# A change to a kernel

A Trainium2 kernel in raw Bass. Each change is traced through the code before it is run; then its result is given, and at the end why.

## The inputs

From the reference program:

~~~python
kernel_name = 'mk_seq_preln_d1_jaxref_r8_34bab7'
~~~

The reference program's inputs, by name, type and shape:

~~~text
L0_attn_x: float32 [2, 2048, 128]
L0_attn_in_W: float32 [128, 128]
L0_attn_in_b: float32 [128]
L0_attn_log_dt: float32 [128]
L0_attn_C: float32 [128, 32, 2]
L0_attn_log_A_real: float32 [128, 32]
L0_attn_A_imag: float32 [128, 32]
L0_attn_D_skip: float32 [128]
L0_attn_glu_W: float32 [256, 128]
L0_attn_glu_b: float32 [256]
L0_attn_out_W: float32 [128, 128]
L0_attn_out_b: float32 [128]
L0_ffn_router_w: float32 [128, 14]
L0_ffn_rms_w: float32 [14, 128]
L0_ffn_w1: float32 [14, 128, 256]
L0_ffn_w2: float32 [14, 256, 128]
L0_ffn_rms_w_s: float32 [2, 128]
L0_ffn_w1_s: float32 [2, 128, 256]
L0_ffn_w2_s: float32 [2, 256, 128]
~~~

## The kernel

This version passes the check below. Parts that the changes do not touch are left out, as marked.

~~~python
from contextlib import ExitStack
import numpy as np
import concourse.bass as bass
from concourse import mybir
F32 = mybir.dt.float32
U32 = mybir.dt.uint32
ALU = mybir.AluOpType
ACT = mybir.ActivationFunctionType
AX = mybir.AxisListType
P = 128
LN_EPS = 1e-5
RMS_EPS = 1.1920929e-07
PI = float(np.pi)
MAGIC = 12582912.0
LOG2E = float(np.log2(np.e))
LN2_HI = 0.693359375
LN2_LO = float(np.log(2.0) - 0.693359375)
TWO_PI = 6.2831850
FACT = [1.0, 1.0, 2.0, 6.0, 24.0, 120.0, 720.0, 5040.0, 40320.0, 362880.0]
def build_kernel(nc, x, in_w, in_b, log_dt, c_par, log_a, a_imag, d_skip, glu_w, glu_b,
                 out_w, out_b, router_w, rms_w, w1, w2, rms_ws, w1s, w2s, out):
    B, L, D = x.shape
    N = a_imag.shape[1]
    NT = B * L // P
    NC = L // P
    NPAIR = D // 2
    NG, HG = 4, D // 4
    PG = HG // 2
    NX = D // 4
    E, ES, HID = w1.shape[0], w1s.shape[0], w1.shape[2]
    EA, HC = E + ES, HID // P
    TOKENS = B * L
    ROUTES = 2 * TOKENS
    STEP = 6
    NBLK = -(-(ROUTES // P + E - 1) // STEP) * STEP
    UNROLL = 2 * STEP
    LOOPS = (NBLK - STEP) // UNROLL
    LOADS = NBLK - STEP + UNROLL
    RB = TOKENS // P + 1
    NULL = E * RB
    NROW = (NULL + 1) * P
    ROW = D + 2
    NOWHERE = 1 << 20
    CH = NT // 4
    TILES = 4
    RSQRT_SEED = float(0x5F1FFFF9)
    SH_FIRST = 18
    SH_TAIL = SH_FIRST + LOOPS
    WOVEN = 8
    SP_PADS = E - 4
    IN_BANKS, OUT_BANKS = (2, 0, 6), (3, 4, 5)
    HALF = NC // 2
    assert NT - SH_TAIL == 2 * TILES
    assert (NBLK - STEP) % UNROLL == 0 and (B, L, D, N) == (2, 2048, 128, 32) and (E, ES, HID) == (14, 2, 256)
    ctx = ExitStack()
    with ctx:
        def sb(name, shape, dt=F32):
            return ctx.enter_context(nc.sbuf_tensor(name, shape, dt))
        def sem(name):
            return ctx.enter_context(nc.semaphore(name))
        bank = [ctx.enter_context(nc.psum_tensor(f"bank{i}", [P, 512], F32)) for i in range(8)]
        x_sb = sb("x_sb", [P, NT, D])
        xn = sb("xn", [P, NT, D])
        xnT = sb("xnT", [P, 2, 512])
        u = sb("u", [P, D, NT])
        v1 = sb("v1", [P, D, 2, N])
        v2 = sb("v2", [P, NPAIR, P])
        area = sb("area", [P, 13312])
        v2_flat = v2[:].rearrange("p q s -> p (q s)")
        xn_flat = xn[:].rearrange("p i d -> p (i d)")
        abb = [a_.rearrange("p (h c) -> p h c", h=HG) for a_ in
               (area[:, 0:2048], area[:, 2048:4096], xn_flat[:, 0:2048], xn_flat[:, 2048:4096])]
        mag = area[:, 4096:8192].rearrange("p (g m) -> p g m", g=NG)
        trig = [t_.rearrange("p (r m) -> p r m", r=2) for t_ in
                (area[:, 8192:10240], area[:, 10240:12288], area[:, 0:2048], area[:, 2048:4096])]
        rnd = area[:, 12288:13312]
        s_bd = sb("s_bd", [P, NPAIR, 2, NT])
        st = sb("st", [P, 2, NX, NT])
        v1_flat = v1[:].rearrange("p h r n -> p (h r n)")
        hank = [h_.rearrange("p (h t) -> p h t", h=HG)
                for h_ in (area[:, 8192:12288], xn_flat, area[:, 0:4096], area[:, 4096:8192])]
        yq = area[:, 0:4096]
        y_sb = xn
        w1_sb = v1_flat[:, 4096:8192].rearrange("p (e m) -> p e m", e=EA)
        w2_sb = v1_flat[:, 0:4096].rearrange("p (e c d) -> p e c d", e=EA, c=HC)
        h0T = v2_flat[:, 0:4096]
        yT = v2_flat[:, 4096:5120].rearrange("p (z m) -> p z m", z=2)
        aT = v2_flat[:, 5120:6144].rearrange("p (z m) -> p z m", z=2)
        sg = v2_flat[:, 6144:7168].rearrange("p (z m) -> p z m", z=2)
        ga = v2_flat[:, 7168:8192].rearrange("p (z m) -> p z m", z=2)
        hx = area[:, 0:NT * 2 * ROW].rearrange("p (i k c) -> p i k c", i=NT, k=2)
        u_flat = u[:].rearrange("p h c -> p (h c)")
        lg, lgm, gt = [u_flat[:, 64 * i:64 * i + TILES * E].rearrange("p (i e) -> p i e", e=E) for i in range(3)]
        oh, sel = [u_flat[:, 192 + 128 * i:192 + 128 * i + 2 * TILES * E].rearrange("p (k i e) -> p k i e", k=2, e=E)
                   for i in range(2)]
        seen, upto, first = [u_flat[:, 448 + 128 * i:448 + 128 * i + (TILES + 1) * E].rearrange("p (e i) -> p e i", e=E)
                             for i in range(3)]
        best = u_flat[:, 896:896 + 8 * TILES].rearrange("p (i n) -> p i n", i=TILES)
        which = u_flat[:, 960:960 + 8 * TILES].bitcast(U32).rearrange("p (i n) -> p i n", i=TILES)
        x2T = u_flat[:, 2048:3072].rearrange("p (z m) -> p z m", z=2)
        w2h = u_flat[:, 3584:4096].rearrange("p (e d) -> p e d", e=ES * HC)
        ended = u_flat[:, 1024:1024 + E]
        cols = u_flat[:, 1056:1058]
        xs = area[:, NT * 2 * ROW:NT * 2 * ROW + UNROLL * ROW].rearrange("p (z c) -> p z c", z=UNROLL)
        xsT = xn_flat[:, 0:768].rearrange("p (z c) -> p z c", z=3)
        act_sb = xn_flat[:, 768:2304].rearrange("p (z c) -> p z c", z=3)
# ... lines 107 to 109 left out
        wc = v2_flat[:, 5120:8192].rearrange("p (z w c) -> p z w c", z=STEP, w=2)
        yl = area[:, 0:8192].rearrange("p (k i d) -> p k i d", k=2, i=NT)
        ident = sb("ident", [P, P])
        exch = sb("exch", [P, P])
# ... lines 114 to 149 left out
        ksb = xnT[:].rearrange("p z m -> p (z m)").rearrange("p (g m) -> p g m", g=NG)
        stats = sb("stats", [P, NT, 6])
        mv = sb("mv", [P, NT, 2])
        ve = sb("ve", [P, NT])
        wsum = sb("wsum", [P, 1])
        rstdr = sb("rstdr", [P, NT])
        shift = sb("shift", [P, CH, 4])
        glubh = sb("glubh", [P, 1])
        rs0 = sb("rs0", [P, NT])
        rs1 = sb("rs1", [P, NT])
        rstd = sb("rstd", [P, NT])
        nmr = sb("nmr", [P, NT])
        rs2 = sb("rs2", [P, NT])
        rs1p = sb("rs1p", [P, NT])
        cbig_flat = cbig[:].rearrange("p q m -> p (q m)")
        upper, ones = cbig_flat[:, 0:P], cbig_flat[:, P:2 * P]
# ... lines 166 to 183 left out
        xs_dram = nc.dram_tensor("xs_dram", [NROW, ROW], F32, kind="Internal")
        y_dram = nc.dram_tensor("y_dram", [ROUTES, D], F32, kind="Internal")
        ab_dram = nc.dram_tensor("ab_dram", [D, 2 * N], F32, kind="Internal")
        kp_dram = nc.dram_tensor("kp_dram", [NG * P, 256], F32, kind="Internal")
# ... lines 188 to 260 left out
        ga_ready = sem("ga_ready")
        h0_ready = sem("h0_ready")
        ids_ready = sem("ids_ready")
        hx_ready = sem("hx_ready")
        hT_ps = sem("hT_ps")
        hT_ready = sem("hT_ready")
        r_ps = sem("r_ps")
        rwm_ps = sem("rwm_ps")
        rwc_ready = sem("rwc_ready")
        x2T_ps = sem("x2T_ps")
        x2T_ready = sem("x2T_ready")
        w2h_ready = sem("w2h_ready")
        tanh_ready = sem("tanh_ready")
        gated = sem("gated")
        ptab_ready = sem("ptab_ready")
        cols_ready = sem("cols_ready")
        rows_ps = sem("rows_ps")
        count_ps = sem("count_ps")
        iota_ready = sem("iota_ready")
        lg_ready = sem("lg_ready")
        ex_ready = sem("ex_ready")
        m_ready = sem("m_ready")
        rank_ps = sem("rank_ps")
        rank_used = sem("rank_used")
        pos_ready = sem("pos_ready")
        sh_ps = sem("sh_ps")
        sh_ready = sem("sh_ready")
        so_ps = sem("so_ps")
        so_added = sem("so_added")
        rows_out = sem("rows_out")
        xs_in = [sem(f"xs_in{z}") for z in range(UNROLL)]
        pool_turn = sem("pool_turn")
        xt_ps = sem("xt_ps")
        xt_ready = sem("xt_ready")
        wc_ready = sem("wc_ready")
        hid_ps = sem("hid_ps")
        act_ready = sem("act_ready")
        yb_ps = sem("yb_ps")
        yb_ready = sem("yb_ready")
        yb_out = [sem(f"yb_out{z}") for z in range(STEP)]
        low_in = [sem(f"low_in{c}") for c in range(CH // 2)]
        high_in = [sem(f"high_in{c}") for c in range(CH)]
        sum_ready = sem("sum_ready")
        out_done = sem("out_done")
        def in_bank(u_):
            if WOVEN <= u_ < SH_FIRST:
                return IN_BANKS[(u_ - WOVEN) % 3]
            return {WOVEN - 3: 2, WOVEN - 1: 3}.get(u_, 6)
        def out_bank(u_):
            return OUT_BANKS[(u_ - WOVEN) // 4] if u_ >= WOVEN else 5 if u_ >= WOVEN - 3 else 7
        def tail_in(u_):
            return u_ % 2
        def tail_out(u_):
            return 6 + (u_ - SH_TAIL) // TILES
        def out_at(u_):
            return P * ((u_ - WOVEN) % 4) if u_ >= WOVEN else P * (u_ - (WOVEN - 3)) if u_ >= WOVEN - 3 else P + P * (u_ % 2)
        x_tok = x.rearrange("b (c p) d -> p (b c) d", p=P)
        y_tok = y_dram.ap().rearrange("(k p i) d -> p k i d", p=P, k=2)
        def table_product(engine, g, r):
            return engine.tensor_tensor(v1[:, g * HG:(g + 1) * HG, r], mag[:, g].rearrange("p (h n) -> p h n", h=HG),
                                        trig[g][:, r].rearrange("p (h n) -> p h n", h=HG), ALU.mult)
        def state_copy(k, r, lo, hi):
            m, e = k // 2, k % 2
            dst = s_bd[64 * e + 32 * r:64 * e + 32 * r + 32, m::2, e, :].rearrange("p x (b c) -> p x b c", b=B)
            src = st[32 * k:32 * k + 32, r].rearrange("p x (b c) -> p x b c", b=B)
            return dst[:, :, :, lo + 1:hi + 1], src[:, :, :, lo:hi]
        def y_tiles(i):
            return y_sb[:, :, 16 * i:16 * i + 16].rearrange("p c (x k) -> p c x k", k=4)
        block = ctx.enter_context(nc.Block())
        @block.sync
        def _(sp):
            sp.dma_start(p33[:, 0:1], log_dt.rearrange("(h o) -> h o", o=1)).then_inc(par_in, 16)
            sp.dma_start(p33[:, 1:N + 1], log_a).then_inc(par_in, 16)
            sp.dma_start(aim[:], a_imag).then_inc(par_in, 16)
            sp.dma_start(cpar[:], c_par).then_inc(par_in, 16)
            def load_x(g):
                sp.dma_start(x_sb[:, 8 * g:8 * g + 8, :], x_tok[:, 8 * g:8 * g + 8, :]).then_inc(x_in[g], 16)
            for g in range(4):
                load_x(g)
            sp.wait_ge(ab_ready, 1)
            sp.dma_start(ab_dram.ap(), ab[:].rearrange("p a n -> p (a n)")).then_inc(ab_out, 16)
            sp.wait_ge(ab_out, 16)
            for g in range(NG):
                src = bass.AP(ab_dram, g * HG * 2 * N, [[0, P], [1, HG * 2 * N]])
                sp.dma_start(abb[g].rearrange("p h c -> p (h c)"), src).then_inc(abb_in[g], 16)
            sp.wait_ge(dskip_zero, 1)
            for b in range(4):
                sp.dma_start(dskip[32 * b:32 * b + 8, :], d_skip.rearrange("(g b r) -> b r g", g=NG, b=4)[b],
                             allow_slow_non_contiguous=True).then_inc(dskip_in, 16)
            for g in range(NG):
                if g == 0:
                    sp.wait_ge(v1_dve, 4)
                elif g == 1:
                    sp.wait_ge(mag_ready, NG)
                    sp.wait_ge(abb_used, NG)
                else:
                    sp.wait_ge(v1_dve, 2 * NG)
                sp.wait_ge(kp_out[g], 16)
                for b in range(4):
                    src = bass.AP(kp_dram, (g * P + 32 * b) * 256, [[1, P], [256, 8], [1, P]])
                    sp.dma_start(hank[g][:, 8 * b:8 * b + 8, :], src).then_inc(hank_in[g], 16)
            sp.wait_ge(xinit_ready, 1)
            sp.dma_start(xs_dram.ap()[NULL * P:NROW, :], xinit[:]).then_inc(pads_out, 16)
            sp.wait_ge(b_ps, NG)
            sp.wait_ge(v2_ps, 16)
            sp.dma_start(w1_sb[:, 0:E], w1.rearrange("e p m -> p e m")).then_inc(ew_in, 16)
            sp.dma_start(w1_sb[:, E:EA], w1s.rearrange("e p m -> p e m")).then_inc(ew_in, 16)
# ... lines 368 to 379 left out
            def block_places(first, n):
                _, places = nc.values_load_multi_w_load_instructions(
                    btab[0:1, bass.ds(first, n)], engines=[mybir.EngineType.SP], min_val=0, max_val=NULL)
                return places
            def load_rows(first, z0, n=4):
                load_blocks(block_places(first, n), z0)
            def load_blocks(places, z0):
                for z, r in enumerate(places, z0):
                    sp.dma_start(xs[:, z, :], xs_rows[:, bass.ds(r, 1), :]
                                 .rearrange("p b c -> p (b c)")).then_inc(xs_in[z], 16)
            first_places = [block_places(z, 4) for z in range(0, UNROLL, 4)]
            sp.wait_ge(rows_out, 16 * 2 * NT)
            for z, places in enumerate(first_places):
                load_blocks(places, 4 * z)
            def written(k, least):
                _, counts = nc.values_load_multi_w_load_instructions(
                    ltab[0:1, k], engines=[mybir.EngineType.SP], min_val=32 * (least // UNROLL), max_val=32 * (LOOPS + 1))
                return counts
            sp.wait_ge(ltab_ready, 1)
            low, high = written(0, TOKENS // P), written(1, ROUTES // P)
# ... lines 400 to 421 left out
            for c in range(CH):
                rows = slice(4 * c, 4 * c + 4)
                sp.wait_ge(sum_ready, c + 1)
                sp.dma_start(out_tok[:, rows], x_sb[:, rows]).then_inc(out_done, 16)
            for z in range(UNROLL):
                sp.wait_ge(xs_in[z], 16 * (LOOPS + (z < STEP + 4)))
# ... lines 428 to 431 left out
        def _(pool):
            g_ = nc.gpsimd
            steps = [0]
            def link(ins):
                steps[0] += 1
                ins.then_inc(pool_step, 1)
                pool.wait_ge(pool_step, steps[0])
# ... lines 439 to 454 left out
            pool.wait_ge(ab_ready, 1)
            link(ts(ey[:], ab[:, 0, :], -24.0, 1.0 / 32, ALU.max, ALU.mult))
            link(ts(em[:], ey[:], 1.0 / FACT[9], None, ALU.mult))
            for k in (8, 7, 6, 5, 4, 3, 2, 1):
# ... lines 459 to 514 left out
            for g in range(4):
                rows = slice(8 * g, 8 * g + 8)
                g_.tensor_tensor(x_sb[:, rows], x_sb[:, rows], outb_bc[:].unsqueeze(1).broadcast_to([P, 8, D]),
                                 ALU.add).then_inc(r0_ready, 1)
            pool.wait_ge(yq_ps, 8)
            ids = hx[:, :, :, D:D + 1].bitcast(U32).rearrange("p i k o -> p i (k o)")
            g_.iota(ids, pattern=[[1, NT], [0, 2]], base=0, channel_multiplier=NT).then_inc(ids_ready, 1)
            pool.wait_ge(t0_ps, NG)
            g_.iota(seen[:, :, 0], pattern=[[RB, E]], base=0, channel_multiplier=0, allow_small_or_imprecise_dtypes=True)
# ... lines 524 to 539 left out
            def send_block(z):
                pool.indirect_dma_start(out=y_dram.ap(), out_offset=bass.IndirectOffsetOnAxis(ap=ybi[:, z:z + 1].bitcast(U32), axis=0),
                                        in_=yb[:, z, :], in_offset=None, bounds_check=last_row,
                                        oob_is_err=False).then_inc(yb_out[z // 2], 16)
# ... lines 544 to 552 left out
        def _(dve):
            v = nc.vector
            steps = [0]
            def link(ins):
                steps[0] += 1
                ins.then_inc(dve_step, 1)
                dve.wait_ge(dve_step, steps[0])
# ... lines 560 to 564 left out
            dve.wait_ge(par_in, 64)
            link(v.tensor_scalar(p33[:], p33[:], -87.0, 88.0, ALU.max, ALU.min))
            link(v.tensor_scalar(z33[:], p33[:], LOG2E, MAGIC + 127.0, ALU.mult, ALU.add))
            link(v.tensor_scalar(q33[:], z33[:], -(MAGIC + 127.0), None, ALU.add))
# ... lines 569 to 589 left out
            def ln_stats(g):
                dve.wait_ge(x_in[g], 16)
                for i in range(8 * g, 8 * g + 8):
                    last = v.bn_stats(stats[:, i, :], x_sb[:, i, :])
                link(last)
            def ln_scale():
# ... lines 596 to 630 left out
            def evict_u(i):
                dve.wait_ge(u_ps, i + 1)
                for c in range(4):
                    last = v.scalar_tensor_tensor(out=u[:, :, 4 * i + c], in0=bank[(i + 2) % 8][:, P * c:P * c + P],
                                                  scalar=rstdr[:, 4 * i + c:4 * i + c + 1], in1=inb_bc[:],
                                                  op0=ALU.mult, op1=ALU.add)
                last.then_inc(u_ready, 1)
            def products(g):
                dve.wait_ge(mag_ready, g + 1)
                dve.wait_ge(trig_ready, g + 1)
                table_product(v, g, 0).then_inc(v1_dve, 1)
                table_product(v, g, 1).then_inc(v1_dve, 1)
# ... lines 643 to 670 left out
            def weigh_states(g):
                dve.wait_ge(b_ps, g + 1)
                x_ = slice(8 * g, 8 * g + 8)
                shape = [P, 2, 8, NT]
                own = bank[g][:].rearrange("p (r x c) -> p r x c", r=2, x=8)
                cross = rnd[:, 512 * (g % 2):512 * (g % 2) + 512].rearrange("p (r x c) -> p r x c", r=2, x=8)
                v.tensor_tensor(st[:, :, x_], lw[:, 1:3, x_].unsqueeze(3).broadcast_to(shape), own, ALU.mult)
                link(v.tensor_tensor(cross, lw[:, 5, x_].unsqueeze(1).unsqueeze(3).broadcast_to(shape), own[:, ::-1], ALU.mult))
                v.tensor_tensor(st[:, :, x_], st[:, :, x_], cross, ALU.add).then_inc(st_dve, 1)
# ... lines 680 to 701 left out
            last.then_inc(sbd_dve, 1)
            for i in range(25, NT):
                last = v.tensor_scalar(x_sb[:, i, :], x_sb[:, i, :], rs1p[:, i:i + 1], nmr[:, i:i + 1], ALU.mult, ALU.add)
            last.then_inc(x0_ready, 1)
            for i in range(1, 8, 2):
                dve.wait_ge(yq_ps, i + 1)
                v.tensor_copy(y_tiles(i), bank[i][:].rearrange("p (x k c) -> p c x k", x=4, k=4)).then_inc(y_dve, 1)
            def glu(c):
                dve.wait_ge(ga_ready, c + 1)
                dve.wait_ge(sg_ready, c + 1)
                if c >= 2:
                    dve.wait_ge(o_ps, c - 1)
                v.scalar_tensor_tensor(out=aT[:, c % 2], in0=sg[:, c % 2], scalar=1.0, in1=ga[:, c % 2],
                                       op0=ALU.add, op1=ALU.mult).then_inc(aT_ready, 1)
            def over_experts(a):
                return a.unsqueeze(2).broadcast_to([P, TILES, E])
            after, nb, cnb, wgt = [x_[:] for x_ in e14]
            def gate_shared(u_):
                dve.wait_ge(tanh_ready, u_ + 1)
                z = half[u_ % 3].rearrange("p e m -> p (e m)")
                v.scalar_tensor_tensor(out=z, in0=z, scalar=1.0, in1=bank[in_bank(u_)][:],
                                       op0=ALU.add, op1=ALU.mult).then_inc(gated, 1)
            def add_group(u_, n):
                dve.wait_ge(so_ps, u_ + n)
                v.tensor_tensor(x_sb[:, u_:u_ + n], bank[out_bank(u_)][:, out_at(u_):out_at(u_) + P * n]
                                .rearrange("p (i d) -> p i d", i=n), x_sb[:, u_:u_ + n], ALU.add).then_inc(so_added, n)
            def chunk_step(c, r, unit):
                norm, routes = c < CH, 0 <= r < CH
# ... lines 730 to 732 left out
                if routes:
# ... lines 734 to 740 left out
                    for i in range(TILES):
                        v.max(best[:, i, :], lg[:, i, :])
                if norm:
                    dve.wait_ge(o_ps, c + 1)
                    v.tensor_tensor(x_sb[:, k], bank[4][:].rearrange("p (i d) -> p i d", i=TILES), x_sb[:, k],
                                    ALU.add).then_inc(x2_ready, 1)
                v.drain()
# ... lines 748 to 754 left out
                if norm:
                    for i in range(TILES * c, TILES * c + TILES):
                        v.bn_stats(stats[:, i, :], x_sb[:, i, :])
                if unit >= 0:
                    gate_shared(unit)
# ... lines 760 to 836 left out
            def add_looped(u_):
                dve.wait_ge(so_ps, u_ + 1)
                row = x_sb[:, bass.ds(u_, 1), :].rearrange("p i d -> p (i d)")
                v.tensor_tensor(row, bank[7][:, P:P + D], row, ALU.add).then_inc(so_added, 1)
            dve.wait_ge(rwm_ps, 1)
            v.scalar_tensor_tensor(out=rw[:], in0=bank[1][:, 0:E], scalar=-1.0 / D, in1=rw[:],
# ... lines 843 to 867 left out
            v.tensor_reduce(cols[:, 1:2], nb, AX.X, ALU.add)
            v.drain()
            v.tensor_tensor(cols[:, 1:2], cols[:, 1:2], srow[:], ALU.add).then_inc(cols_ready, 1)
            dve.wait_ge(rows_ps, 1)
            v.tensor_scalar(etab[0:1, :], bank[1][0:1, P:P + NBLK + STEP], float(HID), None, ALU.mult)
            v.tensor_scalar(btab[0:1, :], bank[1][0:1, 2 * P:2 * P + LOADS], float(NULL), None, ALU.min)
            for k in range(2):
                v.tensor_scalar(last_of[0:1, k], iota_e[0:1, 0:UNROLL:2], cnb[0:1, E - 2 + k:E - 1 + k], -1.0 / UNROLL,
                                ALU.subtract, ALU.mult)
            v.drain()
            v.engine_nop().then_inc(btab_ready, 1)
            v.tensor_scalar(last_of[0:1], last_of[0:1], (UNROLL - 1) / UNROLL - 0.5 + 1.0 / (2 * UNROLL), MAGIC, ALU.add, ALU.add)
            v.drain()
            v.tensor_scalar(ltab[0:1], last_of[0:1], -MAGIC, 32.0, ALU.add, ALU.mult)
            v.drain()
            v.engine_nop().then_inc(ltab_ready, 1)
            dve.wait_ge(o_ps, CH)
            v.engine_nop().then_inc(yb_ready, 2)
            def fetch_weights(at, z):
                r = dve.value_load(etab[0:1, bass.ds(at, 1)], min_val=0, max_val=(E - 1) * HID)
                v.tensor_copy(wc[:, z % STEP], v1_flat.rearrange("p (w m) -> p w m", w=2)[:, :, bass.ds(r, HID)]).then_inc(wc_ready, 1)
            dve.wait_ge(w1_ready, CH)
            dve.wait_ge(ew2_in, 16 * 2 * HC)
            fetch_weights(0, 0)
            fetch_weights(1, 1)
            add_group(WOVEN - 3, 3)
            fetch_weights(2, 2)
            fetch_weights(3, 3)
            for u_ in range(WOVEN, SH_FIRST, 4):
                add_group(u_, min(4, SH_FIRST - u_))
                if u_ == WOVEN:
                    fetch_weights(4, 4)
                    fetch_weights(5, 5)
            def finish_pair(q, p):
                row = z = 2 * p % UNROLL
                dve.wait_ge(yb_ps, q + 4)
                v.tensor_copy(ybi[:, z:z + 2].bitcast(U32), xs[:, row:row + 2, D].bitcast(U32))
                v.tensor_tensor(yb[:, z:z + 2], bank[4 + p % 2][:, 0:2 * D].rearrange("p (j d) -> p j d", j=2),
                                xs[:, row:row + 2, D + 1:D + 2].broadcast_to([P, 2, D]), ALU.mult).then_inc(yb_ready, 2)
                for j in range(2):
                    fetch_weights(q * 2 + (STEP + j), z + j)
            def finish_again(q, p, sent):
                dve.wait_ge(yb_out[p], sent)
                finish_pair(q, p)
            for p in range(STEP):
                finish_pair(p, p)
            add_looped(SH_FIRST)
            with dve.Fori(0, LOOPS - 1) as it:
                for p in range(UNROLL // 2):
                    finish_again(it * (UNROLL // 2) + (STEP + p), p, it * 32 + 32)
                add_looped(it + (SH_FIRST + 1))
            for p in range(STEP // 2):
                finish_again((LOOPS - 1) * (UNROLL // 2) + STEP + p, p, 32 * LOOPS)
            def add_tail(u_):
                dve.wait_ge(so_ps, u_ + TILES)
                v.tensor_tensor(x_sb[:, u_:u_ + TILES], bank[tail_out(u_)][:].rearrange("p (i d) -> p i d", i=TILES),
                                x_sb[:, u_:u_ + TILES], ALU.add).then_inc(so_added, TILES)
                dve.wait_ge(so_added, u_ + TILES)
            dve.wait_ge(so_added, SH_TAIL)
            for c in range(CH):
                rows = slice(4 * c, 4 * c + 4)
                if c % 2 == 0:
                    dve.wait_ge(low_in[c // 2], 16)
                last = v.tensor_tensor(x_sb[:, rows], x_sb[:, rows], yl[:, 0, rows], ALU.add)
            link(last)
            for c in range(CH):
                rows = slice(4 * c, 4 * c + 4)
                if TILES * c >= SH_TAIL:
                    add_tail(TILES * c)
                dve.wait_ge(high_in[c], 16)
                v.tensor_tensor(x_sb[:, rows], x_sb[:, rows], yl[:, 1, rows], ALU.add).then_inc(sum_ready, 1)
        @block.scalar
        def _(act):
            a = nc.scalar
            steps = [0]
            def link(ins):
                steps[0] += 1
                ins.then_inc(act_step, 1)
                act.wait_ge(act_step, steps[0])
            act.dma_start(wnat[:, 0, :], in_w).then_inc(w_in, 16)
            act.dma_start(wnat[:, 1:3, :], glu_w.rearrange("(c p) h -> p c h", p=P)).then_inc(w_in, 16)
            act.dma_start(wnat[:, 3, :], out_w).then_inc(w_in, 16)
            act.dma_start(inb_bc[:], in_b.partition_broadcast(P)).then_inc(b_in, 16)
            act.dma_start(outb_bc[:], out_b.partition_broadcast(P)).then_inc(b_in, 16)
            act.dma_start(glub[:], glu_b.rearrange("(c p) -> p c", p=P), allow_slow_non_contiguous=True).then_inc(b_in, 16)
            act.dma_start(rmsn[0:E, :], rms_w).then_inc(rms_in, 16)
            act.dma_start(rmsn[E:EA, :], rms_ws).then_inc(rms_in, 16)
            act.dma_start(rw[:], router_w).then_inc(rms_in, 16)
            def evict_xnT(i):
                act.wait_ge(xnT_ps, i + 1)
                if i >= 2:
                    act.wait_ge(u_ps, i - 1)
                a.copy(xnT[:, i % 2, :], bank[i % 2][:]).then_inc(xnT_ready, 1)
            act.wait_ge(const_ready, 1)
            act.wait_ge(wT_ps, 1)
            a.copy(wT[:, 0:3].rearrange("p c m -> p (c m)"), bank[4][:, 0:3 * P])
            a.activation(wT[:, 3], bank[4][:, 3 * P:4 * P], ACT.Copy, scale=0.5).then_inc(wT_ready, 1)
            def magnitude(g):
                act.wait_ge(abb_in[g], 16)
                a.activation(mag[:, g].rearrange("p (h n) -> p h n", h=HG), abb[g][:, :, 0:N], ACT.Exp,
                             scale=srow[:, 0:1]).then_inc(mag_ready, 1)
            def sines(g):
                act.wait_ge(arg_ready, g + 1)
                a.activation(trig[g][:, 1], trig[g][:, 1], ACT.Sin, scale=TWO_PI)
                a.activation(trig[g][:, 0], trig[g][:, 0], ACT.Sin, scale=-TWO_PI,
                             bias=halfpi[:]).then_inc(trig_ready, 1)
            for i in range(2):
                evict_xnT(i)
            act.wait_ge(ab_ready, 1)
            a.activation(mag128[:], ab[:, 0, :], ACT.Exp, scale=float(P))
            act.wait_ge(turns_ready, 1)
            a.activation(sn[:], fr[:], ACT.Sin, scale=TWO_PI)
            a.activation(cs128[:], frq[:, 1, :], ACT.Sin, scale=-TWO_PI, bias=halfpi[:])
            a.activation(sh[:], fr[:, 0, :], ACT.Sin, scale=TWO_PI / 2).then_inc(psin_ready, 1)
            for i in range(2, 5):
                evict_xnT(i)
            magnitude(0)
            evict_xnT(5)
            magnitude(1)
            evict_xnT(6)
            evict_xnT(7)
            act.wait_ge(rev_ps, 1)
            a.copy(rstdr[:], bank[1][:, 0:NT]).then_inc(rev_ready, 1)
            magnitude(2)
            magnitude(3)
            def evict_v2(g):
                for i in range(4 * g, 4 * g + 4):
                    act.wait_ge(v2_ps, i + 1)
                    a.copy(v2[:, 4 * i:4 * i + 4, :], bank[4 + i % 3][:]
                           .rearrange("p (q s) -> p q s", q=4)).then_inc(v2_act, 1)
            def evict_k(g):
                act.wait_ge(k_ps, g + 1)
                link(a.copy(ksb[:, g, 127:255], bank[7][:, 0:P]))
                a.activation(ksb[:, g, 127:128], bank[7][:, 0:1], ACT.Identity,
                             bias=dskip[:, g:g + 1]).then_inc(k_ready, 1)
                act.wait_ge(k_ready, g + 1)
                act.dma_start(kp_dram.ap()[g * P:(g + 1) * P, :], ksb[:, g, :]).then_inc(kp_out[g], 16)
            def add_norm(lo, hi):
                for i in range(lo, hi):
                    last = a.activation(x_sb[:, i, :], x_sb[:, i, :], ACT.Identity, bias=nmr[:, i:i + 1],
                                        scale=rs1p[:, i:i + 1])
                return last
            sines(0)
            sines(1)
# ... lines 1012 to 1032 left out
            def copy_states(ks, lo, hi):
                for k in ks:
                    for r in range(2):
                        dst, src = state_copy(k, r, lo, hi)
                        last = a.copy(dst, src)
                return last
            act.wait_ge(sbd_zero, 1)
            add_norm(16, 23)
# ... lines 1041 to 1047 left out
            def gelu(i):
                act.wait_ge(y_ps, i + 1)
                a.activation(yq[:, 512 * i:512 * i + 512], bank[i][:], ACT.Gelu).then_inc(yq_ready, 1)
# ... lines 1051 to 1058 left out
            def copy_yT(c):
                act.wait_ge(yT_ps, c + 1)
                if c >= 2:
                    act.wait_ge(ag_ps, c - 1)
                a.copy(yT[:, c % 2], bank[0][:]).then_inc(yT_ready, 1)
            def gate_glu(c):
                act.wait_ge(ag_ps, c + 1)
                if c >= 2:
                    act.wait_ge(aT_ready, c - 1)
                a.activation(ga[:, c % 2], bank[2][:], ACT.Identity, bias=glub[:, 0:1]).then_inc(ga_ready, 1)
                a.activation(sg[:, c % 2], bank[3][:], ACT.Tanh, bias=glubh[:], scale=0.5).then_inc(sg_ready, 1)
            def normalise(c):
                act.wait_ge(scale_ready, c + 1)
                k = slice(4 * c, 4 * c + 4)
                for i in range(4):
                    last = a.activation(hx[:, 4 * c + i, 0, 0:D], x_sb[:, 4 * c + i, :], ACT.Identity,
                                        bias=shift[:, c, i:i + 1], scale=roots[:, c, 0, i:i + 1])
                last.then_inc(h0_ready, 1)
                act.wait_ge(h0_ready, c + 1)
                a.copy(hx[:, k, 1, 0:D], hx[:, k, 0, 0:D]).then_inc(hx_ready, 1)
            def copy_h0T(c):
                act.wait_ge(hT_ps, c + 1)
                a.copy(h0T[:, 512 * c:512 * c + 512], bank[0][:]).then_inc(hT_ready, 1)
            def copy_x2T(c):
                act.wait_ge(x2T_ps, c + 1)
                if c >= 2:
                    act.wait_ge(r_ps, c - 1)
                a.copy(x2T[:, c % 2], bank[5][:]).then_inc(x2T_ready, 1)
            def tanh_shared(u_):
                act.wait_ge(sh_ps, u_ + 1)
                if u_ >= 3:
                    act.wait_ge(so_ps, u_ - 2)
                a.activation(half[u_ % 3].rearrange("p e m -> p (e m)"), bank[in_bank(u_)][:], ACT.Tanh,
                             scale=0.5).then_inc(tanh_ready, 1)
            def exp_logits(c):
                act.wait_ge(lg_ready, c + 1)
                if c:
                    act.wait_ge(pos_ready, c)
                a.activation(e2[:], less[:], ACT.Exp)
                a.activation(gt, lgm, ACT.Exp).then_inc(ex_ready, 1)
# ... lines 1099 to 1104 left out
            for i in range(CH + 1):
                if i >= 1:
                    exp_logits(i - 1)
                if i < CH:
                    copy_x2T(i)
                if i >= 1:
                    copy_h0T(i - 1)
                if i == CH - 1:
                    tanh_shared(WOVEN - 3)
                if i < CH:
                    if i == 0:
                        act.wait_ge(ew_in, 32)
                    if i == 1:
                        act.wait_ge(ew2_in, 16 * 2 * HC)
                        a.activation(w2h, w2_sb[:, E:EA].rearrange("p e c d -> p (e c) d"), ACT.Copy,
                                     scale=0.5).then_inc(w2h_ready, 1)
                    for e in (E, E + 1) if i == 0 else (2 * i - 2, 2 * i - 1):
                        last = a.activation(w1_sb[:, e, :], w1_sb[:, e, :], ACT.Copy, scale=rmsT[:, e:e + 1])
                    last.then_inc(w1_ready, 1)
                    normalise(i)
                if i >= 2:
                    tanh_shared(i - 2 if i < CH - 1 else i - 1)
                if i + 3 < CH:
                    copy_yT(i + 3)
                if i + 2 < CH:
                    gate_glu(i + 2)
            def silu_shared(u_, z, at):
                act.wait_ge(sh_ps, u_ + 1)
                a.activation(ysh[:, z].rearrange("p e m -> p (e m)"), bank[at][:], ACT.Silu).then_inc(sh_ready, 1)
            a.activation(spare[:], zero[:], ACT.Silu)
            act.wait_ge(gated, WOVEN)
            a.nop().then_inc(sh_ready, WOVEN)
            for u_ in range(WOVEN, SH_FIRST):
                act.wait_ge(sh_ps, u_ + 1)
                act.wait_ge(so_ps, u_ - 2)
                a.activation(half[u_ % 3].rearrange("p e m -> p (e m)"), bank[in_bank(u_)][:], ACT.Silu).then_inc(sh_ready, 1)
                e = SP_PADS + u_ - WOVEN
                if e < E:
                    if e == SP_PADS:
                        act.wait_ge(ptab_ready, 1)
                    r = act.value_load(ptab[0:1, e:e + 1], min_val=0, max_val=(NULL - 1) * P)
                    act.dma_start(xs_dram.ap()[bass.ds(r, P), :], xinit[:]).then_inc(pads_out, 16)
            a.nop().then_inc(xt_ready, 2)
            a.nop().then_inc(act_ready, 2)
            def copy_xsT(q, p):
                act.wait_ge(xt_ps, q + 1)
                act.wait_ge(hid_ps, q + 1)
                a.copy(xsT[:, p % 3], bank[p % 2][:, 0:2 * P]).then_inc(xt_ready, 1)
            def silu(q, p):
                act.wait_ge(hid_ps, q + 4)
                act.wait_ge(yb_ps, q + 1)
                a.activation(act_sb[:, p % 3], bank[2 + p % 2][:], ACT.Silu).then_inc(act_ready, 1)
            copy_xsT(0, 0)
            silu(0, 0)
            copy_xsT(1, 1)
            for p in range(STEP // 2):
                silu(p + 1, p + 1)
                copy_xsT(p + 2, p + 2)
            with act.Fori(0, LOOPS) as it:
                for p in range(UNROLL // 2):
                    copy_xsT(it * (UNROLL // 2) + (STEP // 2 + p + 2), STEP // 2 + p + 2)
                    silu(it * (UNROLL // 2) + (STEP // 2 + p + 1), STEP // 2 + p + 1)
                    if p == 0:
                        act.wait_ge(so_ps, it + SH_FIRST)
                        silu_shared(it + SH_FIRST, 0, 6)
            for u_ in range(SH_TAIL, NT):
                act.wait_ge(so_ps, u_ - 1)
                silu_shared(u_, u_ % 2, tail_in(u_))
        @block.tensor
        def _(pe):
            mm, tr = nc.tensor.matmul, nc.tensor.transpose
            def keep_busy(at, n):
                for _ in range(n):
                    mm(at, ident[:], wT[:, 0:2], start=True, stop=True)
            pe.wait_ge(const_ready, 1)
            pe.wait_ge(w_in, 48)
            pe.wait_ge(centred, 1)
            for c in range(4):
                last = tr(bank[4][:, P * c:P * c + P], wnat[:, c, :], ident[:])
            last.then_inc(wT_ps, 1)
            def turn_x(i):
                if i % 2 == 0:
                    pe.wait_ge(x_in[i // 2], 16)
                if i >= 2:
                    pe.wait_ge(xnT_ready, i - 1)
                for c in range(4):
                    last = mm(bank[i % 2][:, P * c:P * c + P], x_sb[:, 4 * i + c, :], exch[:], start=True, stop=True)
                last.then_inc(xnT_ps, 1)
            def project_in(i):
                pe.wait_ge(xnT_ready, i + 1)
                if i == 0:
                    pe.wait_ge(wT_ready, 1)
                if i == 7:
                    pe.wait_ge(rev_ready, 1)
                for c in range(4):
                    last = mm(bank[(i + 2) % 8][:, P * c:P * c + P], xnT[:, i % 2, P * c:P * c + P], wT[:, 0, :],
                              start=True, stop=True)
                last.then_inc(u_ps, 1)
            def states(g):
                pe.wait_ge(v1_dve, 2 * g + 2)
                pe.wait_ge(u_ready, 8)
                if g == 2:
                    pe.wait_ge(rms_ready, 1)
                if g == 3:
                    pe.wait_ge(cbig_ready, 1)
                for x_ in range(8):
                    for r in range(2):
                        for k in range(4):
                            h = HG * g + 4 * x_ + k
                            last = mm(bank[g][32 * k:32 * k + 32, 256 * r + 32 * x_:256 * r + 32 * x_ + 32],
                                      v1[:, h, r, :], u[:, h, :], start=True, stop=True)
                last.then_inc(b_ps, 1)
            def turn_tables(g):
                pe.wait_ge(v1_dve, 2 * g + 2)
                for i in range(4 * g, 4 * g + 4):
                    if i >= 3:
                        pe.wait_ge(v2_act, i - 2)
                    for q in range(4):
                        p = 4 * i + q
                        last = tr(bank[4 + i % 3][:, P * q:P * q + P], v1[:, 2 * p:2 * p + 2].rearrange("p h r n -> p (h r n)"), ident[:])
                    last.then_inc(v2_ps, 1)
            def impulse(g):
                if g == 0:
                    pe.wait_ge(cbig_ready, 1)
                else:
                    pe.wait_ge(k_ready, g)
                pe.wait_ge(v2_act, 4 * g + 4)
                for i in range(4):
                    for b in range(4):
                        p = PG * g + 4 * b + i
                        last = mm(bank[7][32 * b:32 * b + 8, 0:P], cbig[:, p, :], v2[:, p, :],
                                  start=(i == 0), stop=(i == 3), skip_group_check=True)
                last.then_inc(k_ps, 1)
            turn_x(0)
            for i in range(8):
                if i < 7:
                    turn_x(i + 1)
                if i == 7:
                    pe.wait_ge(xnT_ready, 8)
                    pe.wait_ge(scaled, 1)
                    mm(bank[1][:, 0:NT], exch[:], rstd[:], start=True, stop=True).then_inc(rev_ps, 1)
                project_in(i)
            pe.wait_ge(u_ready, 2)
# ... lines 1248 to 1281 left out
            def read_states(i):
                for p in range(8 * i, 8 * i + 8):
                    m, x_ = p % 2, p // 2
                    last = mm(bank[i][64 * m:64 * m + 64, P * (x_ % 4):P * (x_ % 4) + P],
                              s_bd[:, p].rearrange("p e c -> p (e c)"), v2[:, p, :],
                              start=False, stop=(x_ % 4 == 3), skip_group_check=True)
                last.then_inc(y_ps, 1)
            def turn_gelu(i):
                pe.wait_ge(yq_ready, i + 1)
                for q in range(4):
                    last = tr(bank[i][:, P * q:P * q + P], yq[:, 512 * i + P * q:512 * i + P * q + P], ident[:])
                last.then_inc(yq_ps, 1)
# ... lines 1294 to 1304 left out
            def turn_y(c):
                if c:
                    pe.wait_ge(yT_ready, c)
                if c >= 4:
                    pe.wait_ge(hT_ready, c - 3)
                for q in range(4):
                    last = tr(bank[0][:, P * q:P * q + P], y_sb[:, 4 * c + q, :], ident[:])
                last.then_inc(yT_ps, 1)
            def glu_products(c):
                pe.wait_ge(yT_ready, c + 1)
                if c:
                    pe.wait_ge(ga_ready, c)
                    pe.wait_ge(sg_ready, c)
                mm(bank[2][:], wT[:, 1, :], yT[:, c % 2], start=True, stop=True)
                mm(bank[3][:], wT[:, 2, :], yT[:, c % 2], start=True, stop=True).then_inc(ag_ps, 1)
            def project_out(c):
                pe.wait_ge(aT_ready, c + 1)
                if c:
                    pe.wait_ge(x2_ready, c)
                for q in range(4):
                    last = mm(bank[4][:, P * q:P * q + P], aT[:, c % 2, P * q:P * q + P], wT[:, 3, :], start=True, stop=True)
                last.then_inc(o_ps, 1)
            def turn_h0(c):
                pe.wait_ge(h0_ready, c + 1)
                pe.wait_ge(yT_ready, min(c + 4, CH))
                if c:
                    pe.wait_ge(hT_ready, c)
                for q in range(4):
                    last = tr(bank[0][:, P * q:P * q + P], hx[:, 4 * c + q, 0, 0:D], ident[:])
                last.then_inc(hT_ps, 1)
            def turn_x2(c):
                pe.wait_ge(x2_ready, c + 1)
                if c:
                    pe.wait_ge(x2T_ready, c)
                for q in range(4):
                    last = tr(bank[5][:, P * q:P * q + P], x_sb[:, 4 * c + q, :], ident[:])
                last.then_inc(x2T_ps, 1)
            def route(c):
                pe.wait_ge(x2T_ready, c + 1)
                pe.wait_ge(rwc_ready, 1)
                if c:
                    pe.wait_ge(lg_ready, c)
                for i in range(TILES):
                    last = mm(bank[1][:, E * i:E * i + E], x2T[:, c % 2, P * i:P * i + P], rw[:], start=True, stop=True)
                last.then_inc(r_ps, 1)
            def count_routes(c):
                pe.wait_ge(m_ready, c + 1)
                if c:
                    pe.wait_ge(pos_ready, c)
                here = bank[7][:, 0:TILES * E]
                mm(here, upper, seen[:, :, 1:TILES + 1].rearrange("p e i -> p i e"), start=True, stop=False)
                mm(here, ones, upto[:, :, 0:TILES].rearrange("p e i -> p i e"), start=False, stop=True).then_inc(rank_ps, 1)
# ... lines 1357 to 1377 left out
            def shared_out(u_):
                if u_ < WOVEN:
# ... lines 1380 to 1382 left out
                    elif 2 <= u_ < WOVEN - 3:
                        pe.wait_ge(so_added, u_ - 1)
                else:
                    pe.wait_ge(sh_ready, u_ + 1)
# ... lines 1387 to 1390 left out
                elif u_ == WOVEN + 8:
                    pe.wait_ge(so_added, WOVEN)
                for e in range(ES * HC):
                    last = mm(bank[out_bank(u_)][:, out_at(u_):out_at(u_) + D], half[u_ % 3][:, e, :],
                              w2h[:, e, :] if u_ < WOVEN else w2_sb[:, E + e // HC, e % HC, :],
                              start=(e == 0), stop=(e == ES * HC - 1))
                last.then_inc(so_ps, 1)
            turn_y(0)
            keep_busy(bank[4][:, 0:256], 1)
# ... lines 1400 to 1439 left out
            shared_out(WOVEN)
            shared_in(WOVEN + 3)
            pe.wait_ge(cols_ready, 1)
            mm(bank[1][0:1, P:2 * P], cols[:, 0:1], ident[:], start=True, stop=True)
            mm(bank[1][0:1, 2 * P:3 * P], cols[:, 1:2], ident[:], start=True, stop=True).then_inc(rows_ps, 1)
            pe.wait_ge(pos_ready, CH)
            for u_ in range(WOVEN + 1, SH_FIRST):
                shared_out(u_)
                if u_ + 3 < SH_FIRST:
                    shared_in(u_ + 3)
            pe.wait_ge(sh_ready, SH_FIRST)
            pe.wait_ge(x2_ready, CH)
            def shared_in_loop(u_):
                pe.wait_ge(sh_ready, u_)
                for e in range(ES * HC):
                    last = mm(bank[6][:, P * e:P * e + P], w1_sb[:, E + e // HC, P * (e % HC):P * (e % HC) + P],
                              h0T[:, bass.ds(u_ * P, P)], start=True, stop=True)
                last.then_inc(sh_ps, 1)
            def shared_out_loop(u_):
                pe.wait_ge(sh_ready, u_ + 1)
                for e in range(ES * HC):
                    last = mm(bank[7][:, P:P + D], ysh[:, 0, e, :],
                              w2_sb[:, E + e // HC, e % HC, :], start=(e == 0), stop=(e == ES * HC - 1))
                last.then_inc(so_ps, 1)
            pe.nop().then_inc(hid_ps, 3)
            pe.nop().then_inc(yb_ps, 3)
            def turn_rows(q, loads, p):
                for j in range(2):
                    pe.wait_ge(xs_in[(2 * p + j) % UNROLL], loads)
                pe.wait_ge(xt_ready, q + 1)
                for j in range(2):
                    last = tr(bank[p % 2][:, P * j:P * j + P], xs[:, (2 * p + j) % UNROLL, 0:D], ident[:])
                last.then_inc(xt_ps, 1)
            def first_matrix(q, p):
                pe.wait_ge(xt_ready, q + 3)
                pe.wait_ge(wc_ready, q * 2 + 2)
                pe.wait_ge(act_ready, q + 1)
                for j in range(2):
                    for c in range(HC):
                        last = mm(bank[2 + p % 2][:, HID * j + P * c:HID * j + P * c + P],
                                  wc[:, (2 * p + j) % STEP, 1, P * c:P * c + P], xsT[:, p % 3, P * j:P * j + P],
                                  start=True, stop=True)
                last.then_inc(hid_ps, 1)
            def second_matrix(q, p, kept=None):
                pe.wait_ge(act_ready, q + 3)
                if kept is not None:
                    pe.wait_ge(yb_ready, kept)
                for j in range(2):
                    for c in range(HC):
                        last = mm(bank[4 + p % 2][:, D * j:D * j + D], act_sb[:, p % 3, HID * j + P * c:HID * j + P * c + P],
                                  wc[:, (2 * p + j) % STEP, 0, P * c:P * c + P], start=(c == 0), stop=(c == HC - 1))
                last.then_inc(yb_ps, 1)
            turn_rows(0, 16, 0)
            pe.wait_ge(so_added, SH_FIRST)
            first_matrix(0, 0)
            turn_rows(1, 16, 1)
            for p in range(STEP // 2):
                second_matrix(p, p, 2 * p if p else None)
                first_matrix(p + 1, p + 1)
                turn_rows(p + 2, 16, p + 2)
            with pe.Fori(0, LOOPS) as it:
                for p in range(UNROLL // 2):
                    g = STEP // 2 + p
                    turn_rows(it * (UNROLL // 2) + (g + 2), it * 16 + 16 * (1 + 2 * (g + 2) // UNROLL), g + 2)
                    first_matrix(it * (UNROLL // 2) + (g + 1), g + 1)
                    second_matrix(it * (UNROLL // 2) + g, g, it * UNROLL + 2 * g)
                    if p == 0:
                        shared_in_loop(it + SH_FIRST)
                    if p == 1:
                        pe.wait_ge(so_added, it + SH_FIRST)
                        shared_out_loop(it + SH_FIRST)
            pe.wait_ge(xt_ready, NBLK // 2 + 4)
            pe.wait_ge(act_ready, NBLK // 2 + 3)
            pe.wait_ge(so_added, SH_TAIL)
            def tail_first(u_):
                pe.wait_ge(sh_ready, max(SH_TAIL, u_ - 1))
                for e in range(ES * HC):
                    last = mm(bank[tail_in(u_)][:, P * e:P * e + P], w1_sb[:, E + e // HC, P * (e % HC):P * (e % HC) + P],
                              h0T[:, P * u_:P * u_ + P], start=True, stop=True)
                last.then_inc(sh_ps, 1)
            def tail_second(u_):
                pe.wait_ge(sh_ready, u_ + 1)
                for e in range(ES * HC):
                    last = mm(bank[tail_out(u_)][:, D * (u_ % TILES):D * (u_ % TILES) + D], ysh[:, u_ % 2, e, :],
                              w2_sb[:, E + e // HC, e % HC, :], start=(e == 0), stop=(e == ES * HC - 1))
                last.then_inc(so_ps, 1)
            tail_first(SH_TAIL)
            for u_ in range(SH_TAIL, NT):
                if u_ + 1 < NT:
                    tail_first(u_ + 1)
                tail_second(u_)
_INS = ['L0_attn_x', 'L0_attn_in_W', 'L0_attn_in_b', 'L0_attn_log_dt', 'L0_attn_C', 'L0_attn_log_A_real',
        'L0_attn_A_imag', 'L0_attn_D_skip', 'L0_attn_glu_W', 'L0_attn_glu_b', 'L0_attn_out_W', 'L0_attn_out_b',
        'L0_ffn_router_w', 'L0_ffn_rms_w', 'L0_ffn_w1', 'L0_ffn_w2', 'L0_ffn_rms_w_s', 'L0_ffn_w1_s', 'L0_ffn_w2_s']
def kernel(**inputs):
    import concourse.bacc as bacc
    from concourse.bass_utils import run_bass_kernel_spmd
    nc = bacc.Bacc("TRN2", target_bir_lowering=False, num_devices=1)
    arrays, args = {}, []
    for name in _INS:
        a = np.ascontiguousarray(inputs[name])
        arrays[f"in_{name}"] = a
        args.append(nc.dram_tensor(f"in_{name}", a.shape, mybir.dt.from_np(a.dtype), kind="ExternalInput").ap())
    out = nc.dram_tensor("out_x", (2, 2048, 128), F32, kind="ExternalOutput").ap()
    build_kernel(nc, *args, out)
    r = run_bass_kernel_spmd(nc, [arrays], core_ids=[0])
    return r.results[0]["out_x"]
~~~

## The check

Each version is built for the chip and then run in the instruction-level simulator with its race detector on. The run must end, and the outputs must be finite and agree with the reference within bounds. A version can fail by a data race, a semaphore race, a deadlock, NaN or inf, wrong values, a read of memory that it has not written, or a refusal by the build. The simulator fills memory that was never written with NaN and refuses most reads of bytes that still belong to an earlier tile.

## Change 1, to the kernel above

~~~diff
--- before.py
+++ after.py
@@ -44,13 +44,13 @@
     CH = NT // 4
     TILES = 4
     RSQRT_SEED = float(0x5F1FFFF9)
-    SH_FIRST = 18
+    SH_FIRST = 20
     SH_TAIL = SH_FIRST + LOOPS
     WOVEN = 8
     SP_PADS = E - 4
     IN_BANKS, OUT_BANKS = (2, 0, 6), (3, 4, 5)
     HALF = NC // 2
-    assert NT - SH_TAIL == 2 * TILES
+    assert TILES < NT - SH_TAIL <= 2 * TILES
     assert (NBLK - STEP) % UNROLL == 0 and (B, L, D, N) == (2, 2048, 128, 32) and (E, ES, HID) == (14, 2, 256)
     ctx = ExitStack()
     with ctx:
@@ -311,7 +311,7 @@
         def tail_in(u_):
             return u_ % 2
         def tail_out(u_):
-            return 6 + (u_ - SH_TAIL) // TILES
+            return 6 + (u_ - (NT - 2 * TILES)) // TILES
         def out_at(u_):
             return P * ((u_ - WOVEN) % 4) if u_ >= WOVEN else P * (u_ - (WOVEN - 3)) if u_ >= WOVEN - 3 else P + P * (u_ % 2)
         x_tok = x.rearrange("b (c p) d -> p (b c) d", p=P)
@@ -918,11 +918,11 @@
                 add_looped(it + (SH_FIRST + 1))
             for p in range(STEP // 2):
                 finish_again((LOOPS - 1) * (UNROLL // 2) + STEP + p, p, 32 * LOOPS)
-            def add_tail(u_):
-                dve.wait_ge(so_ps, u_ + TILES)
-                v.tensor_tensor(x_sb[:, u_:u_ + TILES], bank[tail_out(u_)][:].rearrange("p (i d) -> p i d", i=TILES),
-                                x_sb[:, u_:u_ + TILES], ALU.add).then_inc(so_added, TILES)
-                dve.wait_ge(so_added, u_ + TILES)
+            def add_tail(u_, end):
+                dve.wait_ge(so_ps, end)
+                v.tensor_tensor(x_sb[:, u_:end], bank[tail_out(u_)][:, D * (u_ % TILES):].rearrange("p (i d) -> p i d", d=D),
+                                x_sb[:, u_:end], ALU.add).then_inc(so_added, end - u_)
+                dve.wait_ge(so_added, end)
             dve.wait_ge(so_added, SH_TAIL)
             for c in range(CH):
                 rows = slice(4 * c, 4 * c + 4)
@@ -932,8 +932,8 @@
             link(last)
             for c in range(CH):
                 rows = slice(4 * c, 4 * c + 4)
-                if TILES * c >= SH_TAIL:
-                    add_tail(TILES * c)
+                if TILES * (c + 1) > SH_TAIL:
+                    add_tail(max(SH_TAIL, TILES * c), TILES * (c + 1))
                 dve.wait_ge(high_in[c], 16)
                 v.tensor_tensor(x_sb[:, rows], x_sb[:, rows], yl[:, 1, rows], ALU.add).then_inc(sum_ready, 1)
         @block.scalar
@@ -1155,11 +1155,11 @@
                 act.wait_ge(yb_ps, q + 1)
                 a.activation(act_sb[:, p % 3], bank[2 + p % 2][:], ACT.Silu).then_inc(act_ready, 1)
             copy_xsT(0, 0)
+            copy_xsT(1, 1)
             silu(0, 0)
-            copy_xsT(1, 1)
             for p in range(STEP // 2):
+                copy_xsT(p + 2, p + 2)
                 silu(p + 1, p + 1)
-                copy_xsT(p + 2, p + 2)
             with act.Fori(0, LOOPS) as it:
                 for p in range(UNROLL // 2):
                     copy_xsT(it * (UNROLL // 2) + (STEP // 2 + p + 2), STEP // 2 + p + 2)
@@ -1490,13 +1490,15 @@
                                   wc[:, (2 * p + j) % STEP, 0, P * c:P * c + P], start=(c == 0), stop=(c == HC - 1))
                 last.then_inc(yb_ps, 1)
             turn_rows(0, 16, 0)
-            pe.wait_ge(so_added, SH_FIRST)
+            turn_rows(1, 16, 1)
+            pe.wait_ge(so_added, SH_FIRST - TILES)
             first_matrix(0, 0)
-            turn_rows(1, 16, 1)
             for p in range(STEP // 2):
+                turn_rows(p + 2, 16, p + 2)
+                first_matrix(p + 1, p + 1)
+                if p == 1:
+                    pe.wait_ge(so_added, SH_FIRST)
                 second_matrix(p, p, 2 * p if p else None)
-                first_matrix(p + 1, p + 1)
-                turn_rows(p + 2, 16, p + 2)
             with pe.Fori(0, LOOPS) as it:
                 for p in range(UNROLL // 2):
                     g = STEP // 2 + p
~~~

### Trace

1. The diff, hunk by hunk.
 - Constants: `SH_FIRST` 18 to 20, so `SH_TAIL` moves; the assert is loosened.
 - `tail_out`: the PSUM bank of the tail outputs is now based on `NT - 2 * TILES`.
 - DVE `add_tail(u_, end)`: ragged group, bank 6 or 7, `so_ps`, `so_added`, `x_sb`.
 - DVE final loop: new condition and start for `add_tail`.
 - ACT prologue: `copy_xsT` moved ahead of `silu`; banks 0-3, `xsT`, `act_sb`, `xt_ready`, `act_ready`.
 - PE prologue: `turn_rows` and `first_matrix` moved ahead of `second_matrix`; the `so_added` wait is split into 16 and 20; banks 0-5.

2. Constants. NT = 32, CH = 8, ROUTES = 8192. 64 + 13 = 77 rounds up to NBLK = 78, UNROLL = 12, LOOPS = 72/12 = 6. SH_TAIL goes from 24 to 26 and NT - SH_TAIL = 6. The assert `4 < 6 <= 8` holds. Units 0-19 are woven, 20-25 looped, 26-31 tail: 32 in all.

3. Woven units 18 and 19. `in_bank(18)` = IN_BANKS[10 % 3] = 0, `in_bank(19)` = IN_BANKS[2] = 6. `out_bank` for 16..19 is OUT_BANKS[2] = 5, at columns 0, 128, 256, 384, so the index stays legal and the bank is exactly filled. The PE loop `range(WOVEN + 1, SH_FIRST)` runs outputs 9..19 and inputs 12..19. The waits of `shared_in` are partly left out. The printed ACT side waits `sh_ps >= u_+1` and `so_ps >= u_-2`, so half[18 % 3] is rewritten only after output 15, its last reader. In ACT's pad code e = 10 + u - 8 stays below 14 only for u = 8..11, so no extra pad DMA arises.

4. DVE groups. `range(8, 20, 4)` gives 8, 12, 16, each with n = 4. `add_group(16, 4)` waits `so_ps >= 20` and reads bank 5 columns 0:512. Output 19 is on PE before any wait on that add, so there is no cycle. `so_added` passes 8, 12, 16, 20.

5. Does unit 19 in bank 6 meet `shared_in_loop(20)`, which also writes bank 6? PE waits `sh_ready, SH_FIRST` = 20 first. ACT supplies WOVEN = 8 plus 12 increments attached to activations, so all woven reads of banks 2, 0 and 6 are complete. That also frees bank 0 for `turn_rows(0)` and bank 2 for `first_matrix(0)`.

6. PE prologue, bank ownership. New order: turn 0 (bank 0), turn 1 (bank 1), wait 16, first 0 (bank 2); p=0: turn 2 (bank 0), first 1 (bank 3), second 0 (bank 4); p=1: turn 3 (bank 1), first 2 (bank 2), wait 20, second 1 (bank 5); p=2: turn 4 (bank 0), first 3 (bank 3), second 2 (bank 4).
 Banks 3 and 4 held outputs 8..11 and 12..15. `so_added >= 16` means both DVE reads have finished. Bank 5 holds 16..19, and its first rewrite follows `pe.wait_ge(so_added, SH_FIRST)`. The Trainium skill's PSUM page says two engines on one bank and quadrant collide even at different columns; here no bank is written before its reader's count arrives.

7. `turn_rows(1)` now runs before any `so_added` wait, and writes bank 1. Is DVE perhaps still reading bank 1 for `etab` and `btab`? Formerly the wait on 18 came after those reads in DVE order. Now `turn_rows` waits `xs_in[2]` and `xs_in[3]` at 16. Those DMAs take their row from `block_places(...)`, which reads `btab`. DVE writes `etab` and `btab` from bank 1, then `v.drain()` and `v.engine_nop().then_inc(btab_ready, 1)`. The SP wait on `btab_ready` is among left-out lines, but the printed SP read of `btab` needs it on any correct run. The chain DVE read, drain, btab_ready, SP load, xs_in, PE closes it.

8. Prologue counts. ACT's nop gives xt_ready 2 and act_ready 2; PE's give hid_ps 3 and yb_ps 3; DVE's gives yb_ready 2.
 - turn 0 and turn 1 need xt_ready 1 and 2: met by the nop.
 - copy 0 needs xt_ps 1, hid_ps 1; copy 1 needs 2 and 2: met.
 - first 0: xt_ready 3, wc_ready 2, act_ready 1.
 - silu 0: hid_ps 4, yb_ps 1: met after first 0.
 - turn 2: xt_ready 3, so copy 0 has emptied bank 0. first 1: xt_ready 4, act_ready 2.
 - second 0: act_ready 3, after silu 0.
 - copy 2: xt_ps 3; silu 1: hid_ps 5.
 - turn 3: xt_ready 4. first 2: xt_ready 5, act_ready 3, so bank 2 is emptied. second 1: act_ready 4, yb_ready 2.
 - copy 3: xt_ps 4, hid_ps 4; silu 2: hid_ps 6.
 - turn 4: xt_ready 5. first 3: xt_ready 6, act_ready 4, wc_ready 8.
 The last, wc_ready 8, comes from `finish_pair(0)`, which needs yb_ps 4, the second 0 already issued. DVE reaches it after `add_group(16,4)`, which needs only woven outputs. second 2 needs act_ready 5 and yb_ready 4. No cycle.

9. Hand-over to the loops. PE it=0, p=0 does turn 5, first 4, second 3; ACT does copy 5, silu 4. The prologues end at turn 4, first 3, second 2 and copy 4, silu 3, so nothing is doubled or dropped. turn 5 needs xt_ready 6; second 3 needs act_ready 6 (silu 3) and yb_ready 6 (`finish_pair(1)`), both reachable.
 xsT has three slots: copy 3 over slot 0 needs first 0. wc slots 0,1 are refilled only once second 0 is done.

10. Looped units. it=0: `shared_in_loop(20)` waits sh_ready 20; ACT waits so_ps 20 and sh_ps 21; `shared_out_loop(20)` waits so_added 20 and sh_ready 21. DVE adds 20 after `finish_pair(5)`. it=3: PE waits so_added 23, given by the add of 22. it=5: unit 25 needs so_added 25. DVE's Fori, 5 trips, adds 21..25 and reaches 26.

11. Tail inputs. PE waits xt_ready 43, act_ready 42, so_added 26. Copies 0..40 plus 2 give 43; silus 0..39 plus 2 give 42. `tail_first(26)` goes to bank 0, 27 to bank 1, 28 to bank 0 after sh_ready 27, 31 to bank 1 after sh_ready 30. Does ACT's silu of 26 overwrite ysh slot 0 while output 25 still reads it? Its own `so_ps >= 25` does not forbid that. But it also needs sh_ps 27, incremented by `tail_first(26)`, which follows so_added 26 and hence the completed output 25.

12. Tail outputs. `tail_out`: 26, 27 give 6 + 2//4 = 6 and 6; 28..31 give 7. Columns 256, 384, then 0..384. Bank 6 was last read by ACT for unit 25, finished by sh_ready 27; bank 7 was last read by `add_looped(25)`.
 DVE: c=5 tests 24 > 26, false. c=6 calls `add_tail(26, 28)`: so_ps 28, bank 6 from column 256, a [P, 2, 128] view, so_added 28. c=7 calls `add_tail(28, 32)`: bank 7 whole, so_added 32. Shapes match, with one PSUM and one SBUF input. During the bank 6 read PE writes banks 0, 1 and 7 only.

13. Row ordering. Rows 24 and 25 came through `add_looped`, closed by `dve.wait_ge(so_added, SH_TAIL)`; low sums end with `link(last)`; each `add_tail` waits on its own count before the high sum. No row is missed or added twice.

14. Forecast. No fault was found. The riskiest new access is `turn_rows(1)` into bank 1 ahead of the `so_added` wait, closed by the xs_in wait behind `btab_ready`; next is PE in banks 3 and 4 after so_added 16, closed by that count. Left-out parts of `shared_in` and `shared_out` leave a small remainder. The version is expected to pass.

Verdict before the run: it passes the check (chance of passing: 88 in 100).

### Result

The version passed the check. It also gave the right result on a Trainium2 chip.

## Why change 1 passed

A near version failed with a data race:

~~~text
PsumBankConflict: PSUM bank conflict (core 0): PE WRITE(bank3) and the earlier DVE READ(bank3) both use PSUM bank 3, partitions 0-31, and nothing orders them: the earlier instruction is DVE instruction #642 and engine PE is only synchronized with DVE instructions through #641.
Prior Instruction I-2419 : DVE TensorTensor out=[dt.float32@x_sb_set+1024:[[4096, 128], [1, 512]]] in=[dt.float32@bank3_set:[[512, 128], [1, 512]], dt.float32@x_sb_set+1024:[[4096, 128], [1, 512]]] op=AluOpType.add  update:S[so_added]+=4
[cut]
~~~

From that version to this one:

~~~diff
--- before.py
+++ after.py
@@ -1492,9 +1492,10 @@
             turn_rows(0, 16, 0)
             turn_rows(1, 16, 1)
+            pe.wait_ge(so_added, SH_FIRST - TILES)
             first_matrix(0, 0)
             for p in range(STEP // 2):
                 turn_rows(p + 2, 16, p + 2)
                 first_matrix(p + 1, p + 1)
-                if p == 0:
+                if p == 1:
                     pe.wait_ge(so_added, SH_FIRST)
                 second_matrix(p, p, 2 * p if p else None)
~~~

The fragile place is the PE prologue. `first_matrix(1, 1)` now precedes any wait on 20, and it writes bank 3. That bank held shared outputs 8 to 11, which `add_group` at unit 8 reads into `x_sb` rows 8 to 11. This is the message's pair: the DVE read at `x_sb_set+1024` that gives `so_added` 4.

`wc_ready` 4 does not cover the read, because `fetch_weights(3, 3)` comes just before that add on DVE. This fits "only synchronized with DVE instructions through #641".

The near version had its only new-order wait after `first_matrix(1, 1)`. The passing one puts `pe.wait_ge(so_added, SH_FIRST - TILES)` before `first_matrix(0, 0)`. The value 16 is reached only when the groups at 8 and 12 are done, which frees banks 3 and 4. The wait on 20 may then move to p == 1, because `second_matrix(0, 0)` uses bank 4 and `second_matrix(1, 1)` is the first to write bank 5, read by the group at 16.

The deciding rule is that engines sharing a bank and quadrant must be ordered. The message enforces it, and the Trainium skill's PSUM page says such accesses raise a hardware error. The pass on the chip is reported by its run.

The trace in hindsight. The forecast was right. Step 6 decided it: banks 3 and 4 are freed by 16, bank 5 by 20.

Step 7 is false in "`turn_rows(1)` now runs before any `so_added` wait". `shared_out(16)` earlier runs `pe.wait_ge(so_added, WOVEN)`, a wait on 8. DVE reaches 8 with `add_group(WOVEN - 3, 3)`, after its `etab` and `btab` reads of bank 1. A printed line therefore closes that bank, whereas the step rested on SP's left-out `btab_ready` wait.

Step 3 leaned partly on the left-out `shared_in`; the passing run settles that doubt, as it does the prologue cycle tested in step 8 and the ragged tail of step 12.

To carry over. When PE work is hoisted over a counted wait, list the PSUM bank each hoisted matmul writes, find that bank's last reader on another engine, and check that a remaining wait reaches that reader's count before the write. Waits on other semaphores may stop one instruction short.
